# A change to a kernel

A Trainium2 kernel in raw Bass. Each change is traced through the code before it is run; then its result is given, and at the end why.

## The inputs

The reference program's inputs, by name, type and shape:

~~~text
x: float32 [50000, 128]
src: int32 [25000]
dst: int32 [25000]
edge_attr_16: float32 [25000, 16]
L0_gnn_W1: float32 [128, 256]
L0_gnn_b1: float32 [256]
L0_gnn_W2: float32 [256, 128]
L0_gnn_b2: float32 [128]
L1_gnn_w1l: float32 [128, 128]
L1_gnn_b1l: float32 [128]
L1_gnn_w1r: float32 [128, 128]
L1_gnn_w2l: float32 [128, 128]
L1_gnn_b2l: float32 [128]
L1_gnn_w2r: float32 [128, 128]
L2_gnn_lin_w: float32 [3, 128, 128]
L2_gnn_edge_w1: float32 [3, 16, 128]
L2_gnn_edge_b1: float32 [3, 128]
L2_gnn_edge_w2: float32 [3, 128, 128]
L2_gnn_edge_b2: float32 [3, 128]
L2_gnn_bias: float32 [3, 128]
L2_gnn_ln_w: float32 [3, 128]
L2_gnn_ln_b: float32 [3, 128]
L3_gnn_W_in: float32 [128, 128]
L3_gnn_a_src_in: float32 [2, 64]
L3_gnn_a_dst_in: float32 [2, 64]
L3_gnn_b_in: float32 [128]
L3_gnn_W_h: float32 [2, 128, 128]
L3_gnn_a_src_h: float32 [2, 2, 64]
L3_gnn_a_dst_h: float32 [2, 2, 64]
L3_gnn_b_h: float32 [2, 128]
L3_gnn_W_out: float32 [128, 128]
L3_gnn_a_src_out: float32 [2, 64]
L3_gnn_a_dst_out: float32 [2, 64]
L3_gnn_b_out: float32 [128]
~~~

## The kernel

This version passes the check below. Parts that the changes do not touch are left out, as marked.

~~~python
import concourse.bass as bass
from concourse import mybir
from contextlib import ExitStack
P = 128
N = 50000
E = 25000
D = 128
ED = 16
T = -(-E // P)
EP = T * P
QUADS = T // 4
QR = 4 * P
HALF = T // 2
NROW = EP + N
GW = D + 2
BIG = 1.0e30
FAR = 1.0e6
LN_EPS = 1e-5
PLAIN_QUADS = -(-N // QR)
PLAIN_TURNS = PLAIN_QUADS // 2
CARRY_ROW = {1: 0, 2: 32, 3: 64, 4: 96}
# ... lines 22 to 27 stand in the diff
class Steps:
    def __init__(self, sem, order, by=1, start=0, stages=KINDS, turns=QUADS):
        self.sem, self.order, self.by, self.start, self.stages, self.turns = sem, order, by, start, stages, turns
    def at(self, stage, turn, step=None):
        names = self.order.get(self.stages[stage], ())
        before = self.turns * sum(len(self.order.get(k, ())) for k in self.stages[:stage])
        k = 0 if step is None else names.index(step) + 1
        return turn * (self.by * len(names)) + (self.start + self.by * (before + k))
    def last(self, stage, turn, step):
        return self.at(stage, turn, step) - self.by * len(self.order[self.stages[stage]])
class Lagged:
    def __init__(self, sems, order, by=1):
        self.sems, self.order, self.by = sems, order, by
    def sem(self, q):
        return self.sems[q[2]]
    def at(self, q, step):
        m, c, _ = q
        k = self.by * len(self.order)
        return m * k + (c * k + self.by * (self.order.index(step) + 1))
# ... lines 47 to 52 left out
def gnn_program(nc, a, out):
    f32, i32, bf16 = mybir.dt.float32, mybir.dt.int32, mybir.dt.bfloat16
    ALU, ACT, AX = mybir.AluOpType, mybir.ActivationFunctionType, mybir.AxisListType
    ds = bass.ds
    ctx = ExitStack()
    with ctx:
        def sb(name, shape, dt=f32):
            return ctx.enter_context(nc.sbuf_tensor(name, shape, dt))
# ... lines 61 to 72 left out
        ident = sb("ident", [P, P])
        iota_row = sb("iota_row", [P, P])
        eps = sb("eps", [P, 1])
        ones_row, ones_bias = (sb(n, [P, P], bf16) for n in ("ones_row", "ones_bias"))
        w1 = sb("w1", [P, 256])
        w2 = sb("w2", [P, 2, D])
        b1 = sb("b1", [P, 2])
        w1l, w1r, w2l, w2r = (sb(n, [P, D]) for n in ("w1l", "w1r", "w2l", "w2r"))
        b1l = sb("b1l", [P, 1])
# ... lines 82 to 90 left out
        b2_r, b2l_r, lnw_r, lnb_r, gout_r, c2_r = (
            sb(n, [P, D]) for n in ("b2_r", "b2l_r", "lnw_r", "lnb_r", "gout_r", "c2_r"))
        bias_r = sb("bias_r", [P, D])
        rel, deg, wgcn, winv, wl2, dis2, te1, te2, te3, te4 = (
            sb(n, [P, T]) for n in ("rel", "deg", "wgcn", "winv", "wl2", "dis2", "te1", "te2", "te3", "te4"))
        idx_all, idx_l2, idx_dst, idx_x, idx_src = (
# ... lines 97 to 100 left out
        FI4 = sb("FI4", [HALF, 4, 2, P])
# ... lines 102 to 104 left out
        V = sb("V", [HALF, 6, 2, P])
        W4 = sb("W4", [HALF, 4, 2, P])
        HS = sb("HS", [HALF, 4, 2, P])
        ends = sb("ends", [HALF, 2, 12])
# ... lines 109 to 113 left out
        G = sb("G", [P, T, GW])
        NV = sb("NV", [P, 4, T])
        ES = sb("ES", [P, 2, T])
        PT = sb("PT", [P, 4, T])
        idx_slot = sb("idx_slot", [P, 8], i32)
        S = sb("S", [P, 8, P])
        LO = sb("LO", [P, 8, P])
        CR = sb("CR", [P, 2, GW])
# ... lines 122 to 127 stand in the diff
        M = XIN
        U = sb("U", [P, 4, D])
        GN = sb("GN", [P, 4, D])
        UT = sb("UT", [P, QR])
        OT = sb("OT", [P, QR])
        H1T = sb("H1T", [P, 2, QR])
        RO = sb("RO", [P, 4, GW])
        RB = sb("RB", [P, 4, D])
# ... lines 136 to 138 left out
        sd, rs, nb = (sb(n, [P, 4]) for n in ("sd", "rs", "nb"))
# ... lines 140 to 165 left out
        PNB = {k: [lend(11808 + 32 * k + 4 * b, 4) for b in (0, 1)] for k in (1, 2, 3)}
# ... lines 167 to 176 left out
        is_part = lend(2 * ROOM + 9200, 3)
        E8 = lend(2 * ROOM + 9300, 4, 8 * ED)
        node_val, node_src = (lend(2 * ROOM + 10000 + k * 2 * T, T, 2) for k in (0, 1))
# ... lines 180 to 185 stand in the diff
            return t.rearrange("p (j c) -> p j c", j=4)
        F_IN = {"F": [gated(S), gated(LO), gated(H1T), F4[:, :, :]],
                "FO": [gated(S), gated(LO), OWN[:, :, :], RO[:, :, :]]}
        F_HT = [UT, OT]
# ... lines 190 to 192 left out
        PS = ctx.enter_context(nc.psum_tensor("PS", [P, 8, 512], f32))
        def bank(b, w=D, k=4):
            return PS[:, b, 0:k * w].rearrange("p (j c) -> p j c", j=k)
        def sums_of(kind, h, j, w, rows=P):
# ... lines 197 to 207 left out
        def wide(v, n):
            return v.unsqueeze(2).to_broadcast([v.shape[0], v.shape[1], n])
        def on4(v):
            return v.unsqueeze(1).to_broadcast([P, 4, D])
# ... lines 212 to 216 left out
        p_dve = sem("p_dve")
# ... lines 218 to 221 left out
        p_ready = sem("p_ready")
        e_ld = sem("e_ld")
        e_split = Steps(sem("e_split"), {"E": ("high", "rest1", "mid", "rest2", "placed")}, 1, 0, ["E"], QUADS)
# ... lines 225 to 229 left out
        AGG = ("C1", "C2", "S1", "S2", "LA", "LB", "GA", "GZ")
        four = ("t3", "t2", "t1", "t0")
        def steps(name, order, by=1, start=0):
# ... lines 233 to 241 stand in the diff
        xin = steps("xin", {k: ("rows",) for k in ("C2", "S2", "LB", "GZ")}, 16)
        eas = steps("eas", {k: ("attr",) for k in ("LA", "LB")}, 16)
        st_t = steps("st_t", {k: ("table",) for k in KINDS if k != "GZ"}, 16)
        st_x = steps("st_x", {k: ("rows",) for k in ("X", "C2", "S1", "S2", "LB")}, 16)
# ... lines 246 to 265 stand in the diff
        vd2 = steps("vd2", {"LB": ("lnw", "lnb", "x", "stats", "aggr")})
        vd3 = steps("vd3", {"LB": ("rs", "nb")})
        ad2 = steps("ad2", {"LB": ("sd", "g")})
        BEHIND = {"S2": 2, "LB": 2}
# ... lines 270 to 274 left out
        m_v = Steps(sem("m_v"), {"mid": ("es", "max", "maxes", "own", "owns", "power", "weights")}, 1, 0, ["mid"], 0)
        m_a = Steps(sem("m_a"), {"mid": ("exp",)}, 1, 0, ["mid"], 0)
        def lagged(name, order, by=1):
            return Lagged([sem(f"{name}_{b}") for b in (0, 1)], order, by)
# ... lines 279 to 290 left out
        def beside(name, order, by=1, turns=PLAIN_QUADS):
# ... lines 292 to 306 left out
        LAST = QUADS - 1
# ... lines 308 to 315 left out
        def alone(eng, *waits):
            for _, value in waits:
                eng.compute_val(value)
            eng.wait_ge(c_pool, 13)
            for sm, value in waits:
                eng.wait_ge(sm, value)
        def ready(eng, *waits):
            waits = [(c.sem(q), c.at(q, step)) for c, q, step in waits if q is not None]
            if len(waits) == 1:
                eng.wait_ge(*waits[0])
            elif waits:
                alone(eng, *waits)
        LAGS = 3
        def plain_stage(eng, body):
            for i in range(6):
                body(i // 2, i % 2)
            with eng.Fori(3, PLAIN_TURNS - 1) as m:
                for b in (0, 1):
# ... lines 334 to 339 stand in the diff
        def by_fours(eng, body, ahead):
            whole = PLAIN_QUADS // 4
            for k in range(4):
                body(0, k)
# ... lines 344 to 396 left out
                dve.wait_ge(gat[j].sem, gat[j].at(s, LAST, "rows"))
# ... lines 398 to 460 left out
            pe.wait_ge(m_v.sem, m_v.at(0, mid, "own"))
# ... lines 462 to 482 left out
        def _(sp):
# ... lines 484 to 527 left out
                    sp.wait_ge(gat[j].sem, gat[j].at(0, m, "rows"))
# ... lines 529 to 565 left out
            def beside_gathers(s):
                ph = ATTENTION.index(s)
                kind = BESIDE[ph]
                def at(m, k):
                    if isinstance(m, int):
                        return min((4 * m + k) * QR, N - QR)
                    return m * (4 * QR) + k * QR
                def load(m, k):
                    if not isinstance(m, int) or m:
                        used, step = (f_t, "turn") if kind == "F" else (f_v, "sum")
# ... lines 576 to 579 left out
                def store(m, k):
                    if isinstance(m, int) and 4 * m + k == PLAIN_QUADS - 1:
                        sp.wait_ge(f_st[k - 1].sem, f_st[k - 1].at(ph, m, "rows"))
                    sp.wait_ge(f_v.sem, f_v.at(ph, quad_of(m, k), "rows" if kind == "F" else "sum"))
                    if kind == "F":
                        sp.dma_start(plain_rows(TAB[s + 1], at(m, k) + EP), F_OUT[k % 2][:, :, :]).then_inc(f_st[k].sem, 16)
                    else:
                        sp.dma_start(plain_rows(out, at(m, k)), F_SUM[k][:, :, :]).then_inc(f_st[k].sem, 16)
                def step(m, k):
                    here, behind = shifted(m, k, 0), shifted(m, k, 4)
# ... lines 590 to 596 left out
            for s, kind in STAGES[1:]:
# ... lines 598 to 604 left out
                def quad(n):
                    return LAST - n if isinstance(n, int) else n * (-1) + LAST
                def load_attr(n):
# ... lines 608 to 614 stand in the diff
                    sp.dma_start(OWNS[h][:, :, 0:w], quad_rows(OWN_SRC[s], quad(n))).then_inc(own[h].sem, 16)
                def load_x(n):
                    first = isinstance(n, int) and n == 0
                    used = vd2 if kind == "LB" and not first else vd
                    sp.wait_ge(used.sem, used.at(s, n) if first else used.last(s, n, "x"))
                    sp.dma_start(XIN[:, :, :], quad_rows(X_SRC[s], quad(n))).then_inc(xin.sem, 16)
                def store_x(n):
                    if kind in ("C2", "S2", "LB"):
                        made = vd2 if kind == "LB" else vd
                        sp.wait_ge(made.sem, made.at(s, n, "x"))
                        sp.dma_start(quad_rows(X_DST[s], quad(n)), RB[:, :, :]).then_inc(st_x.sem, 16)
                def store(n):
                    astep, rows = {"C2": ("g", GN[:, :, :]), "C1": ("rows", RO[:, :, 0:D]),
                                   "S1": ("rA", RO[:, :, 0:D]), "S2": ("rows", RO[:, :, 0:D]),
                                   "LA": ("rows", RO[:, :, 0:D]), "LB": ("rows", RO[:, :, :]),
                                   "GA": ("rows", RO[:, :, :])}[kind]
                    done = ad_t if kind in ad_t.order else ad
                    sp.wait_ge(done.sem, done.at(s, n, astep))
                    sp.dma_start(quad_rows(TAB[s + 1], quad(n)), rows).then_inc(st_t.sem, 16)
                    if kind == "S1":
                        sp.wait_ge(vd.sem, vd.at(s, n, "rB"))
                        sp.dma_start(quad_rows(X_DST[s], quad(n)), RB[:, :, :]).then_inc(st_x.sem, 16)
                if kind == "LB":
# ... lines 638 to 653 left out
                    for n in (LAST - 2, LAST - 1, LAST):
                        turn(n)
                    store_x(LAST)
# ... lines 657 to 667 stand in the diff
                        load_x(n + 1)
# ... lines 669 to 675 stand in the diff
                            store(k)
                if kind in eas.order:
# ... lines 678 to 806 left out
                    pool.wait_ge(own[b].sem, own[b].at(s, m, "rows"))
# ... lines 808 to 841 left out
        def _(dve):
            v = nc.vector
            count = [0]
            def link(ins):
                count[0] += 1
                ins.then_inc(p_dve, 1)
                dve.wait_ge(p_dve, count[0])
# ... lines 849 to 854 left out
            FI, A, last, cm0, lm1, lm0, lm = FI4[:, 0], A4[:, 0], V[:, 0], V[:, 1], V[:, 2], V[:, 3], V[:, 4]
# ... lines 856 to 895 left out
                last_ = v.scalar_tensor_tensor(W4[:, 3, b], LMB[:, b, :], cb[:, 1, b:b + 1], HS[:, 1, b],
                                               ALU.add, ALU.max)
# ... lines 898 to 905 stand in the diff
                for k in (0, 1):
                    link(v.tensor_tensor(avt, WX[:, l, 0:D], av[2 * l + k], ALU.mult))
                    link(v.tensor_reduce(WX[:, l, D + 2 * k:D + 2 * k + 2], avt.rearrange("p (h c) -> p h c", h=2),
                                         AX.X, ALU.add))
# ... lines 910 to 938 left out
            dve.wait_ge(p_p, 3)
            v.tensor_copy(deg[:, :], PS[:, 0, 0:T])
# ... lines 941 to 946 stand in the diff
            v.memset(relK[:, :], -1.0)
            link(v.tensor_scalar(keep[:, :], relL[:, :], 1.0, None, ALU.is_equal))
            def of_tile(t, j):
                return t.rearrange("p (q j) -> p j q", j=4)[:, j, :]
            for j in (3, 2, 1, 0):
                for i in range(j + 1, 5):
                    row = CARRY_ROW[i]
# ... lines 954 to 1012 left out
            def hidden(q):
                if q is None:
                    return
                ready(dve, (q_p[1], q, "h1b"))
                done(q, 1, v.tensor_scalar(PH1[:, 1, :], PS[:, 2, :], b1[:, 1:2], 0.0, ALU.add, ALU.max))
# ... lines 1018 to 1033 left out
            def rows(q, t):
                if q is None:
                    return
                ready(dve, (q_p[3], q, f"r{t}"), (q_st[f"t{t}"], earlier(q, 1), f"t{t}"))
                done(q, 3, v.tensor_copy(PR[t], pair(6)))
# ... lines 1039 to 1043 left out
                    dve.wait_ge(gat[j].sem, gat[j].at(0, m, "rows"))
# ... lines 1045 to 1057 left out
                dve.wait_ge(ad.sem, ad.at(0, turn_of(q), "sd"))
# ... lines 1059 to 1103 left out
            dve.wait_ge(p_a, 2)
            link(v.reciprocal(wgcn[:, :], te3[:, :]))
            link(v.reciprocal(te4[:, :], te4[:, :]))
# ... lines 1107 to 1112 stand in the diff
                weight = {"C": wgcn, "S": winv}.get(KINDS[s][0])
                dve.wait_ge(agg.sem, agg.at(s, n, "t0") - 2)
                if j == 3:
# ... lines 1116 to 1118 left out
                    firsts = FS[:, h, :].rearrange("p (i c) -> p i c", c=FIRSTS + 32)[:, :, 0]
# ... lines 1120 to 1136 left out
            def messages(s, n, h):
                dve.wait_ge(pd_e.sem, pd_e.at(s, n, "em"))
                for j in (3, 2, 1, 0):
                    dve.wait_ge(gat[j].sem, gat[j].at(s, n, "rows"))
                    t = n * (-4) + (4 * LAST + j)
                    row = G[:, ds(t, 1), 0:D]
                    v.scalar_tensor_tensor(row, row, wl2[:, ds(t, 1)], bank(5)[:, j:j + 1, :],
                                           ALU.mult, ALU.add).then_inc(mprod.sem, 1)
            def step(s, n, ins, name, *meanwhile):
# ... lines 1146 to 1148 left out
                alone(dve, (vd.sem, vd.at(s, n, name)))
            def sums(s, n, x_, k="", w1_=(), w2_=()):
# ... lines 1151 to 1155 left out
                i.then_inc(vd.sem, 1)
                for work in w2_:
                    work()
            def coef(s, n, k="", w1_=()):
# ... lines 1160 to 1165 stand in the diff
            def finish(s, kind, n, h, ahead, turn=0):
                Q4 = n * (-4) + 4 * LAST
                s3, s2, s1, s0 = ahead
                if kind in ONE_BANK:
# ... lines 1170 to 1189 stand in the diff
                    dve.wait_ge(ad.sem, ad.last(s, n, "g"))
# ... lines 1191 to 1205 stand in the diff
                    step(s, n, v.tensor_tensor(U4, A, own4, ALU.add), "comb", s3)
                    dve.wait_ge(xin.sem, xin.at(s, n, "rows"))
                    dve.wait_ge(st_x.sem, st_x.at(s, n))
                    dve.wait_ge(ad.sem, ad.last(s, n, "g"))
# ... lines 1210 to 1222 left out
                    dve.wait_ge(hself.sem, hself.at(s, n, "own"))
                    if kind == "GA":
                        dve.wait_ge(pd.sem, pd.last(s, n, "uT"))
                    step(s, n, v.tensor_tensor(U4, A, own4, ALU.add), "comb", s3)
# ... lines 1227 to 1236 left out
                        step(s, n, v.tensor_tensor(U[:, :, :], U[:, :, :], on4(gout_r[:, :]), ALU.add), "bias")
                        dve.wait_ge(xin.sem, xin.at(s, n, "rows"))
# ... lines 1239 to 1245 left out
            def finish_lb(s, n, h, ahead):
                s3, s2, s1, s0 = ahead
# ... lines 1248 to 1257 left out
                    dve.wait_ge(ad2.sem, ad2.at(s, n - 2, "sd"))
# ... lines 1259 to 1276 left out
                    dve.wait_ge(ad.sem, ad.at(s, n, "sd"))
# ... lines 1278 to 1283 left out
                    dve.wait_ge(xin.sem, xin.at(s, n - 1, "rows"))
# ... lines 1285 to 1299 left out
            def beside_gathers(s):
                ph = ATTENTION.index(s)
                kind = BESIDE[ph]
                def rows(m, k):
                    dve.wait_ge(f_r.sem, f_r.at(ph, quad_of(m, k), "rows"))
                    if not isinstance(m, int) or 4 * m + k > 1:
                        q, b = shifted(m, k, 2)
                        dve.wait_ge(f_st[b].sem, f_st[b].at(ph, q, "rows"))
                    v.tensor_copy(F_OUT[k % 2][:, :, :], pair(2 + 2 * (k % 2))).then_inc(f_v.sem, 1)
                def bias(m, k):
                    dve.wait_ge(f_x[k].sem, f_x[k].at(ph, m, "rows"))
                    v.tensor_tensor(F_X[k], F_X[k], on4(gout_r[:, :]), ALU.add).then_inc(f_v.sem, 1)
                def total(m, k):
                    dve.wait_ge(f_in[k].sem, f_in[k].at(ph, m, "rows"))
                    dve.wait_ge(f_v.sem, f_v.at(ph, quad_of(m, k), "bias"))
# ... lines 1315 to 1317 left out
                def step(m, k):
# ... lines 1319 to 1324 left out
            for s, kind in STAGES:
                if kind == "X":
                    continue
                if kind in ATTENDED:
                    beside_gathers(s)
# ... lines 1330 to 1335 stand in the diff
                    if kind == "LB":
                        finish_lb(s, n, h, ahead)
# ... lines 1338 to 1358 left out
        def _(pe):
# ... lines 1360 to 1362 left out
            def mm(o, l, r, start=True, stop=True):
                return nc.tensor.matmul(o, l, r, start=start, stop=stop)
# ... lines 1365 to 1371 left out
            for b in (0, 1):
                turn(PS[0:HALF, 5, b:b + 1], crow[0:1, HALF * b:HALF * b + HALF])
# ... lines 1374 to 1380 stand in the diff
                i = turn(PS[0:1, 5, HALF * b:HALF * b + HALF], V[:, 2, b, P - 1:P])
            i.then_inc(p_p, 1)
            pe.wait_ge(c_load, LOADED)
            pe.wait_ge(p_ready, 1)
            def turn4(o, rows):
                for j in range(4):
                    i = turn(o[:, P * j:P * j + P], rows[:, j, :])
                return i
            def rows4(o, hT, w):
                for j in range(4):
                    i = mm(o[:, j, :], hT[:, P * j:P * j + P], w)
                return i
# ... lines 1393 to 1404 left out
            def hidden(q, half):
                if q is None:
                    return
                ready(pe, (q_a[1], q, "gT"))
                mm(PS[:, 1 + half], w1[:, P * half:P * half + P], PT1[:, :]).then_inc(q_p[1].sem(q), 1)
# ... lines 1410 to 1435 left out
            def rows(q):
                if q is None:
                    return
                ready(pe, (q_a[3], q, "gT"), (q_v[3], earlier(q, 1), "r8"))
                rows4(pair(6), PT3, WX[:, 0, 0:GW]).then_inc(q_p[3].sem(q), 1)
# ... lines 1441 to 1444 left out
                alone(pe, (e_split.sem, e_split.at(0, turn_of(q), "placed")))
# ... lines 1446 to 1474 left out
            def tile(s, n, h, j, between=None):
# ... lines 1476 to 1481 left out
                        pe.wait_ge(mprod.sem, mprod.at(s, n, "t0"))
# ... lines 1483 to 1487 left out
                        pe.wait_ge(vd.sem, vd.at(s, n, "comb") - 2 * len(vd.order[kind]))
# ... lines 1489 to 1491 left out
                def rows_of(i):
                    if kind in ("LA", "LB"):
                        pe.wait_ge(mprod.sem, mprod.at(s, n, f"t{i}"))
                    elif kind not in ATTENDED:
                        pe.wait_ge(gat[i].sem, gat[i].at(s, n, "rows"))
                    return G[:, ds(n * (-4) + (4 * LAST + i), 1), 0:w].rearrange("p t c -> p (t c)")
                pe.wait_ge(sel.sem, sel.at(s, n, f"t{j}"))
                if j == 3:
# ... lines 1500 to 1502 left out
                    r.then_inc(rsum.sem, 1)
# ... lines 1504 to 1507 left out
            def carries(s, n, h):
# ... lines 1509 to 1511 left out
                pe.wait_ge(carry.sem, carry.at(s, n, "firsts"))
                for i in (3, 2, 1, 0):
                    closes = i == 0 or (i == 1 and kind not in ONE_BANK)
                    r = mm(sums_of(kind, h, i, w), LO[0:high, 4 * h + i, :], CR[0:high, h, 0:w], False, closes)
# ... lines 1516 to 1557 stand in the diff
                    pe.wait_ge(ad.sem, ad.at(s, n, "n"))
                    turn4(PS[:, 6], GN).then_inc(pd.sem, 1)
                elif kind == "GA":
                    for t in ahead:
                        t()
                    pe.wait_ge(vd.sem, vd.at(s, n, "norm"))
                    turn4(PS[:, 4], U).then_inc(pd.sem, 1)
# ... lines 1565 to 1570 stand in the diff
                    pe.wait_ge(done.sem, done.at(s, n, name))
                o, w = (bank(7), linw[:, s - 4, :]) if KINDS[s] == "LA" else (pair(6, GW + 2), WX[:, s - 7, :])
                i = mm(o[:, 3 - j, :], OT[:, P * (3 - j):P * (3 - j) + P], w)
                if j == 0:
                    i.then_inc(pd.sem, 1)
            def tail_turn(s, n):
# ... lines 1577 to 1580 left out
                turn4(PS[:, 6 if KINDS[s] == "LB" else 4], GN).then_inc(pd.sem, 1)
            def tail_rows(s, n):
                pe.wait_ge(ad_t.sem, ad_t.at(s, n, "gT"))
# ... lines 1584 to 1587 left out
            def beside_gathers(s):
# ... lines 1589 to 1592 left out
                    pe.wait_ge(f_in[k].sem, f_in[k].at(ph, m, "rows"))
# ... lines 1594 to 1596 left out
                def rows(m, k):
                    n = quad_of(m, k)
                    pe.wait_ge(f_a.sem, f_a.at(ph, n, "hT"))
                    if not isinstance(m, int) or 4 * m + k > 1:
                        pe.wait_ge(f_v.sem, f_v.at(ph, n - 2, "rows"))
                    rows4(pair(2 + 2 * (k % 2)), F_HT[k % 2], WX[:, ph + 1, 0:GW]).then_inc(f_r.sem, 1)
                def step(m, k):
                    here, behind = shifted(m, k, 0), shifted(m, k, 1)
# ... lines 1605 to 1609 left out
            for s, kind in STAGES:
                if kind == "X":
                    continue
# ... lines 1613 to 1621 stand in the diff
                    behind = BEHIND.get(kind, QUADS)
                    def next_carries():
                        if at < LAST:
# ... lines 1625 to 1674 left out
        def _(act):
            def f(o, i, fn, **kw):
                return nc.scalar.activation(o, i, fn, **kw)
# ... lines 1678 to 1705 left out
            def hidden(q):
                if q is None:
                    return
                ready(act, (q_p[1], q, "h1a"))
                f(PH1[:, 0, :], PS[:, 1, :], ACT.Relu, bias=b1[:, 0:1]).then_inc(q_a[1].sem(q), 1)
# ... lines 1711 to 1780 left out
            def weighted(s, n, *tiles):
                for j in tiles:
                    t = n * (-4) + (4 * LAST + j)
                    for h in (0, 1):
                        row = G[:, ds(t, 1), 64 * h:64 * h + 64].rearrange("p t c -> p (t c)")
                        f(row, row, ACT.Copy, scale=PT[:, h, ds(t, 1)])
                    f(G[:, ds(t, 1), D:GW].rearrange("p t c -> p (t c)"),
                      PT[:, 0:2, ds(t, 1)].rearrange("p h t -> p (t h)"), ACT.Copy).then_inc(mprod.sem, 1)
            def carried(s, n, h, *tiles):
                w = GW if KINDS[s] in ATTENDED else D
                kind = KINDS[s]
                for j in tiles:
                    if j == 3:
                        act.wait_ge(rsum.sem, rsum.at(s, n, "rows"))
                        f(CR[0:FIRSTS, h, 0:w], first_sums(kind, w), ACT.Copy).then_inc(carry.sem, 1)
                    if j == 0:
                        row = CARRY_ROW[4]
                        act.wait_ge(agg.sem, agg.at(s, n, "t0"))
# ... lines 1799 to 1834 stand in the diff
                    sqrts(s, n)
                    ahead(0)
                    if at > 1:
# ... lines 1838 to 1845 left out
                elif kind == "LA":
# ... lines 1847 to 1855 left out
                    f(OT[:, :], PS[:, 6, :], ACT.Relu, scale=lnw_c[:, l:l + 1],
                      bias=lnb_c[:, l:l + 1]).then_inc(ad_t.sem, 1)
# ... lines 1858 to 1882 left out
                elif kind == "GA":
# ... lines 1884 to 1886 left out
                    act.wait_ge(pd.sem, pd.at(s, n, "uT"))
                    f(OT[:, :], PS[:, 4, :], ACT.Relu, bias=gb_c[:, s - 8:s - 7]).then_inc(ad.sem, 1)
                else:
                    ahead(3, 2)
# ... lines 1891 to 1896 stand in the diff
                act.wait_ge(pd.sem, pd.at(s, n, "rows"))
                f(RO[:, :, :], pair(6), ACT.Copy).then_inc(done.sem, 1)
                f(NV[:, :, ds(Q4, 4)].rearrange("p k j -> p j k"), pair(6, GW + 2)[:, :, D:GW + 2],
                  ACT.Copy).then_inc(done.sem, 1)
            def tail_turned(s, n):
                act.wait_ge(pd.sem, pd.at(s, n, "gT"))
                f(OT[:, :], PS[:, 6 if KINDS[s] == "LB" else 4, :], ACT.Copy).then_inc(ad_t.sem, 1)
            def tail_out(s, n):
                if KINDS[s] in ("S2", "LA"):
                    act.wait_ge(st_t.sem, st_t.at(s, n))
                    act.wait_ge(pd.sem, pd.at(s, n, "rows"))
                    f(RO[:, :, 0:D], bank(7), ACT.Copy).then_inc(ad_t.sem, 1)
                else:
                    attention_rows(s, n, ad_t)
            def beside_gathers(s):
# ... lines 1912 to 1914 left out
                def turned(m, k):
                    act.wait_ge(f_t.sem, f_t.at(ph, quad_of(m, k), "turn"))
                    f(F_HT[k % 2][:, :], PS[:, k % 2, :], ACT.Relu, bias=gb_c[:, ph:ph + 1]).then_inc(f_a.sem, 1)
                by_fours(act, turned, 0)
            for s, kind in STAGES:
                if kind == "X":
                    continue
# ... lines 1922 to 1927 stand in the diff
                    def next_tiles(*tiles):
                        for j in tiles:
# ... lines 1930 to 1974 left out
~~~

## The check

Each version is built for the chip and then run in the instruction-level simulator with its race detector on. The run must end, and the outputs must be finite and agree with the reference within bounds. A version can fail by a data race, a semaphore race, a deadlock, NaN or inf, wrong values, a read of memory that it has not written, or a refusal by the build. The simulator fills memory that was never written with NaN and refuses most reads of bytes that still belong to an earlier tile.

## Change 1, to the kernel above

~~~diff
--- before.py
+++ after.py
@@ -22,6 +22,8 @@
 FIRSTS = CARRY_ROW[3] + 1
 BIAS = 32
 ONE_BANK = ('C1', 'C2', 'S1', 'S2', 'LA', 'LB')
+TURNED = ("C1", "S1")
+LEAD = 2
 ATTENDED = ("GA", "GZ")
 PARTS = [(w, e) for w in range(3) for e in range(3)][:8]
 KINDS = ["X", "C1", "C2", "S1", "S2", "LA", "LA", "LB", "GA", "GA", "GA", "GZ"]
@@ -122,6 +124,7 @@
         FS = sb("FS", [P, 2, 3 * FIRSTS + 96])
         relK = sb("relK", [P, T])
         keep = sb("keep", [1, T])
+        relB = sb("relB", [P, T])
         OWN = sb("OWN", [P, 4, GW])
         F4 = sb("F4", [P, 4, GW])
         XIN = sb("XIN", [P, 4, D])
@@ -180,6 +183,7 @@
         e_rest = lend(2 * ROOM + 9300 + 512, 2, 4 * ED)
         LBU = (U[:, :, :], OWN[:, :, 0:D])
         OWNS = (OWN, F4)
+        UTB = (UT[:, :], U[:, :, :].rearrange("p j c -> p (j c)"))
         def gated(t):
             return t[:, :, :].rearrange("p s c -> p (s c)")[:, 0:4 * GW].rearrange("p (j c) -> p j c", j=4)
         def rowwise(t):
@@ -233,9 +237,13 @@
             return Steps(sem(name), order, by, start)
         gat = [steps(f"gat{j}", {k: ("rows",) for k in KINDS}, 16) for j in range(4)]
         sel = steps("sel", {k: four for k in AGG})
-        rsum = steps("rsum", {k: ("rows",) for k in AGG})
+        rsum = steps("rsum", {k: ("rows",) for k in AGG if k not in TURNED})
         agg = steps("agg", {k: ("t0",) for k in AGG}, 1, 2)
-        carry = steps("carry", {k: ("firsts", "t0") for k in AGG})
+        carry = steps("carry", {k: ("firsts", "t0") for k in AGG if k not in TURNED})
+        summed = steps("summed", {k: four for k in TURNED})
+        scaled_own = steps("scaled_own", {"C1": ("own",)})
+        own_turned = steps("own_turned", {"S1": ("oT",)})
+        own_kept = steps("own_kept", {"S1": ("oT",)})
         mprod = steps("mprod", {"LA": four, "LB": four, "GA": ("quad",), "GZ": four}, 1, 4)
         own = [Steps(sem(f"own{b}"), {k: ("rows",) for k in ("C1", "C2", "S1", "S2", "GA", "GZ")}, 16, 0, KINDS,
                      (QUADS + 1 - b) // 2) for b in (0, 1)]
@@ -246,20 +254,20 @@
         st_o = [[sem(f"st_o{h}{j}") for j in range(4)] for h in (0, 1)]
         vd = steps("vd", {
             "X": ("stats", "aggr", "rs", "nb"),
-            "C1": ("own", "comb", "h1b"),
+            "C1": ("h1b",),
             "C2": ("own", "comb", "x", "stats", "aggr", "rs", "nb"),
-            "S1": ("comb", "rB"),
+            "S1": ("rB",),
             "S2": ("comb", "x", "stats", "aggr", "rs", "nb"),
             "LA": ("stats", "aggr", "rs", "nb"),
             "LB": ("stats", "aggr", "rs", "nb"),
             "GA": ("den", "comb", "dene", "rden", "norm"),
             "GZ": ("den", "comb", "dene", "rden", "norm", "bias", "x")})
         pd = steps("pd", {
-            "C1": ("uT", "h1a", "h1b", "rows"), "S1": ("oT", "uT", "hT", "rA", "rB"), "S2": ("gT", "rows"),
+            "C1": ("h1a", "h1b", "rows"), "S1": ("hT", "rA", "rB"), "S2": ("gT", "rows"),
             "LA": ("nT", "rows"), "LB": ("gT", "rows"), "GA": ("uT", "rows")}, 1, 4)
         ad = steps("ad", {
-            "X": ("sd", "g"), "C1": ("uT", "h1a", "rows"), "C2": ("sd", "g"),
-            "S1": ("oT", "uT", "hT", "rA"), "S2": ("sd", "g"),
+            "X": ("sd", "g"), "C1": ("h1a", "rows"), "C2": ("sd", "g"),
+            "S1": ("hT", "rA"), "S2": ("sd", "g"),
             "LA": ("sd", "n"), "LB": ("sd", "n"),
             "GA": ("uT", "rows", "nv")})
         ad_t = steps("ad_t", {"S2": ("gT", "rows"), "LB": ("gT", "rows", "nv"), "LA": ("nT", "rows")})
@@ -334,6 +342,16 @@
                     body(m, b)
             for i in range(2 * PLAIN_TURNS - 2, PLAIN_QUADS + LAGS):
                 body(i // 2, i % 2)
+        def by_quads(eng, body, ahead, behind=0):
+            for n in range(-ahead, 2):
+                body(n, n % 2, n // 2)
+            with eng.Fori(1, LAST // 2 - 1) as m:
+                for b in (0, 1):
+                    body(m * 2 + b, b, m)
+            for n in range(LAST - 2, LAST + 1 + behind):
+                body(n, n % 2, n // 2)
+        def among(n, by=0):
+            return not isinstance(n, int) or 0 <= n + by <= LAST
         def turn_of(q):
             m, c, _ = q
             return m + c if c else m
@@ -608,7 +626,7 @@
                     alone(sp, (pd_e.sem, pd_e.at(s, n) if isinstance(n, int) and n == 0 else pd_e.last(s, n, "rT")))
                     sp.dma_start(eat[:, :], EAT[:, ds(quad(n) * QR, QR)]).then_inc(eas.sem, 16)
                 def load_own(n, h):
-                    used, step = {"S1": (pd, "oT")}.get(kind, (vd, "comb"))
+                    used, step = {"S1": (own_turned, "oT"), "C1": (agg, "t0")}.get(kind, (vd, "comb"))
                     first = isinstance(n, int) and n < 2
                     sp.wait_ge(used.sem, used.at(s, 0) if first else used.at(s, n - 2, step))
                     w = GW if kind in ATTENDED else D
@@ -657,11 +675,13 @@
                     store(LAST - 1)
                     store(LAST)
                     continue
-                lag = {"S2": 2, "LA": 1, "GA": 1}.get(kind, 0)
+                lag = {"C1": 3, "S1": 1, "S2": 2, "LA": 1, "GA": 1}.get(kind, 0)
                 def turn(n, h):
-                    at = n if isinstance(n, int) else 2
+                    at = n if isinstance(n, int) else 3
                     if kind in eas.order and at < LAST - 2:
                         load_attr(n + 3)
+                    if kind == "C1" and at >= lag:
+                        store(n - lag)
                     if kind in own[h].order and at < LAST - 1:
                         load_own(n + 2, h)
                     if kind in xin.order and at < LAST:
@@ -669,7 +689,7 @@
                     store_x(n)
                     if kind == "GZ":
                         return
-                    if at >= lag:
+                    if kind != "C1" and at >= lag:
                         store(n - lag)
                     if at == LAST:
                         for k in range(LAST - lag + 1, LAST + 1):
@@ -898,8 +918,10 @@
             link(last_)
             v.scalar_tensor_tensor(V[:, 1], W4[:, 3], 1.0, W4[:, 2], ALU.add, ALU.subtract)
             link(v.tensor_tensor(V[:, 0], W4[:, 2], W4[:, 1], ALU.subtract))
-            v.tensor_scalar_max(V[:, 2], V[:, 0], 0.0)
+            link(v.tensor_scalar_max(V[:, 2], V[:, 0], 0.0))
+            link(v.scalar_tensor_tensor(ends[:, :, 9:10], V[:, 2, :, P - 1:P], 1.0, ends[:, :, 8:9], ALU.add, ALU.mult))
             v.tensor_copy(V[:, 3], dst2)
+            v.tensor_scalar_add(V[:, 5], ends[:, :, 9:10].to_broadcast([HALF, 2, P]), -1.0)
             v.tensor_copy(V[:, 4], srcraw[:, :, :]).then_inc(p_v, 1)
             dve.wait_ge(c_load, LOADED)
             for l in range(4):
@@ -941,6 +963,7 @@
             v.tensor_copy(rel[:, :], PS[:, 1, 0:T])
             v.tensor_copy(te3[:, :], PS[:, 3, 0:T])
             v.tensor_copy(idx_src[:, :], PS[:, 4, 0:T])
+            v.tensor_copy(relB[:, :], PS[:, 6, 0:T])
             v.tensor_copy(relL[:, :], PS[0:1, 5, 0:T])
             link(v.tensor_scalar(te2[:, :], PS[:, 2, 0:T], -FAR, FAR, ALU.mult, ALU.add))
             link(v.scalar_tensor_tensor(relL[:, :], relL[:, :], 1.0, cont[:, :], ALU.add, ALU.mult))
@@ -1107,6 +1130,8 @@
             link(v.tensor_tensor(wl2[:, :], te4[:, :], te2[:, :], ALU.mult))
             link(v.reciprocal(winv[:, :], deg[:, :]))
             link(v.reciprocal(dis2[:, :], dis2[:, :]))
+            link(v.tensor_copy(te3[:, :], idx_dst[:, :]))
+            link(v.scalar_tensor_tensor(dis2[:, :], te3[:, :], FAR / 2, dis2[:, :], ALU.is_lt, ALU.mult))
             v.memset(te4[:, 0:1], 0.0).then_inc(p_ready, 1)
             def select(s, n, h, j):
                 Q4 = n * (-4) + 4 * LAST
@@ -1160,6 +1185,46 @@
                 dve.wait_ge(ad.sem, ad.at(s, n, "sd" + k))
                 step(s, n, v.reciprocal(rs[:, :], sd[:, :]), "rs" + k, *w1_)
                 v.scalar_tensor_tensor(nb[:, :], mv[:, :, 0], -1.0, rs[:, :], ALU.mult, ALU.mult).then_inc(vd.sem, 1)
+            def select_turned(s, n, h, j):
+                Q4 = n * (-4) + 4 * LAST
+                weight = {"C1": wgcn, "S1": winv}[KINDS[s]]
+                dve.wait_ge(agg.sem, agg.at(s, n, "t0") - 2)
+                v.tensor_scalar(S[:, 4 * h + j, :], iota_row[:, :], rel[:, ds(Q4 + j, 1)], weight[:, ds(Q4 + j, 1)],
+                                ALU.is_equal, ALU.mult).then_inc(sel.sem, 1)
+            def carried_rows(n, h):
+                Q4 = n * (-4) + 4 * LAST
+                v.tensor_tensor(LO[:, 4 * h:4 * h + 4, :], iota_row[:, :].unsqueeze(1).to_broadcast([P, 4, P]),
+                                wide(relB[:, ds(Q4, 4)], P), ALU.is_equal)
+            def sums_turned(s, n, h, more):
+                dve.wait_ge(agg.sem, agg.at(s, n, "t0"))
+                for j in (3, 2, 1, 0):
+                    alone(dve, (summed.sem, summed.at(s, n) if j == 3 else summed.at(s, n, f"t{j + 1}")))
+                    from_ = UTB[1 - h][:, 0:1] if j == 3 else UTB[h][:, P * j + P:P * j + P + 1]
+                    v.scalar_tensor_tensor(UTB[h][:, P * j:P * j + P], LO[:, 4 * h + j, :], from_,
+                                           PS[:, 2 * h, P * j:P * j + P], ALU.mult, ALU.add).then_inc(summed.sem, 1)
+                    more(j)
+            def turned_stage(s, kind):
+                def body(n, h, m):
+                    def more(j):
+                        if among(n, 3):
+                            select_turned(s, n + 3, 1 - h, j)
+                    if among(n, 1):
+                        sums_turned(s, n + 1, 1 - h, more)
+                    if kind == "C1" and among(n):
+                        dve.wait_ge(pd.sem, pd.at(s, n, "h1b"))
+                        v.tensor_scalar(H1T[:, 1, :], PS[:, 6, :], b1[:, 1:2], 0.0, ALU.add,
+                                        ALU.max).then_inc(vd.sem, 1)
+                    if among(n, 3):
+                        carried_rows(n + 3, 1 - h)
+                    if kind == "S1" and among(n):
+                        dve.wait_ge(pd.sem, pd.at(s, n, "rB"))
+                        dve.wait_ge(st_x.sem, st_x.at(s, n))
+                        v.tensor_tensor(RB[:, :, :], bank(4), on4(b2l_r[:, :]), ALU.add).then_inc(vd.sem, 1)
+                for n in (0, 1):
+                    for j in (3, 2, 1, 0):
+                        select_turned(s, n, n, j)
+                    carried_rows(n, n)
+                by_quads(dve, body, 1)
             def aggregated(s, n):
                 dve.wait_ge(agg.sem, agg.at(s, n, "t0"))
                 dve.wait_ge(carry.sem, carry.at(s, n, "t0"))
@@ -1170,20 +1235,11 @@
                     A, U4, own4 = bank(2 * h), U[:, :, :], OWNS[h][:, :, 0:D]
                 else:
                     A, U4, own4 = all_sums(h), by_bank(U[:, :, :]), by_bank(OWNS[h][:, :, 0:D])
-                if kind in ("C1", "C2"):
+                if kind == "C2":
                     dve.wait_ge(own[h].sem, own[h].at(s, turn, "rows"))
                     ins = v.tensor_tensor(own4, own4, wide(dis2[:, ds(Q4, 4)], D), ALU.mult)
                     step(s, n, ins, "own")
-                    if kind == "C1":
-                        dve.wait_ge(pd.sem, pd.last(s, n, "uT"))
                     aggregated(s, n)
-                if kind == "C1":
-                    v.tensor_tensor(U4, A, own4, ALU.add).then_inc(vd.sem, 1)
-                    for work in (s3, s2, s1, s0):
-                        work()
-                    dve.wait_ge(pd.sem, pd.at(s, n, "h1b"))
-                    v.tensor_scalar(H1T[:, 1, :], PS[:, 6, :], b1[:, 1:2], 0.0, ALU.add, ALU.max).then_inc(vd.sem, 1)
-                elif kind == "C2":
                     step(s, n, v.tensor_tensor(U4, A, own4, ALU.add), "comb", s3)
                     dve.wait_ge(xin.sem, xin.at(s, n, "rows"))
                     dve.wait_ge(st_x.sem, st_x.at(s, n))
@@ -1191,15 +1247,6 @@
                     step(s, n, v.tensor_tensor(RB[:, :, :], U[:, :, :], XIN[:, :, :], ALU.add), "x", s2)
                     sums(s, n, RB, "", (s1,), (s0,))
                     coef(s, n)
-                elif kind == "S1":
-                    dve.wait_ge(pd.sem, pd.last(s, n, "uT"))
-                    aggregated(s, n)
-                    v.tensor_copy(U4, A).then_inc(vd.sem, 1)
-                    for work in (s3, s2, s1, s0):
-                        work()
-                    dve.wait_ge(pd.sem, pd.at(s, n, "rB"))
-                    dve.wait_ge(st_x.sem, st_x.at(s, n))
-                    v.tensor_tensor(RB[:, :, :], bank(4), on4(b2l_r[:, :]), ALU.add).then_inc(vd.sem, 1)
                 elif kind == "S2":
                     dve.wait_ge(own[h].sem, own[h].at(s, turn, "rows"))
                     aggregated(s, n)
@@ -1330,6 +1377,9 @@
                     attention_middle(dve, v, link, s)
                     if kind == "GZ":
                         dve.wait_ge(m_v.sem, m_v.at(0, ATTENTION.index(s), "weights"))
+                if kind in TURNED:
+                    turned_stage(s, kind)
+                    continue
                 def quad(n, h, s=s, kind=kind, turn=0):
                     more = not isinstance(n, int) or n < LAST - 1
                     ahead = [(lambda j=j: select(s, n + 2, h, j)) if more else (lambda: None) for j in (3, 2, 1, 0)]
@@ -1374,7 +1424,7 @@
                 i = turn(PS[0:HALF, 6, b:b + 1], brow[0:1, HALF * b + 1:HALF * b + HALF + 1])
             i.then_inc(p_p, 1)
             pe.wait_ge(p_v, 3)
-            for c, t in enumerate((V[:, 1], V[:, 2], FI4[:, 0], V[:, 3], V[:, 4])):
+            for c, t in ((0, V[:, 1]), (1, V[:, 2]), (2, FI4[:, 0]), (3, V[:, 3]), (4, V[:, 4]), (6, V[:, 5])):
                 for b in (0, 1):
                     turn(PS[:, c, HALF * b:HALF * b + HALF], t[:, b, :])
             for b in (0, 1):
@@ -1516,42 +1566,9 @@
                 r.then_inc(agg.sem, 1)
             def finish(s, kind, n, h, m, ahead):
                 t3, t2, t1, t0, carry4 = ahead
-                if kind == "C1":
-                    t3()
-                    pe.wait_ge(vd.sem, vd.at(s, n, "comb"))
-                    turn4(PS[:, 4], U).then_inc(pd.sem, 1)
-                    t2()
-                    t1()
-                    t0()
-                    pe.wait_ge(ad.sem, ad.at(s, n, "uT"))
-                    mm(PS[:, 5, :], w1[:, 0:P], UT[:, :]).then_inc(pd.sem, 1)
-                    mm(PS[:, 6, :], w1[:, P:2 * P], UT[:, :]).then_inc(pd.sem, 1)
-                    carry4()
-                    pe.wait_ge(ad.sem, ad.at(s, n, "h1a"))
-                    pe.wait_ge(vd.sem, vd.at(s, n, "h1b"))
-                    for j in range(4):
-                        for k in (0, 1):
-                            i = mm(bank(7)[:, j, :], H1T[:, k, P * j:P * j + P], w2[:, k, :], k == 0, k == 1)
-                    i.then_inc(pd.sem, 1)
-                elif kind == "C2":
+                if kind == "C2":
                     for t in ahead:
                         t()
-                elif kind == "S1":
-                    pe.wait_ge(own[h].sem, own[h].at(s, m, "rows"))
-                    turn4(PS[:, 5], OWNS[h][:, :, 0:D]).then_inc(pd.sem, 1)
-                    t3()
-                    pe.wait_ge(vd.sem, vd.at(s, n, "comb"))
-                    turn4(PS[:, 4], U).then_inc(pd.sem, 1)
-                    t2()
-                    t1()
-                    t0()
-                    pe.wait_ge(ad.sem, ad.at(s, n, "uT"))
-                    mm(PS[:, 6, :], w1l[:, :], UT[:, :], True, False)
-                    mm(PS[:, 6, :], w1r[:, :], OT[:, :], False, True).then_inc(pd.sem, 1)
-                    carry4()
-                    pe.wait_ge(ad.sem, ad.at(s, n, "hT"))
-                    rows4(bank(7), H1T[:, 0, :], w2l[:, :]).then_inc(pd.sem, 1)
-                    rows4(bank(4), H1T[:, 0, :], w2r[:, :]).then_inc(pd.sem, 1)
                 elif kind == "LA":
                     for t in ahead:
                         t()
@@ -1565,6 +1582,56 @@
                 else:
                     for t in ahead:
                         t()
+            def sums_turned(s, n, h, m):
+                def rows_of(j):
+                    return G[:, ds(n * (-4) + (4 * LAST + j), 1), 0:D].rearrange("p t c -> p (t c)")
+                for j in (3, 2, 1, 0):
+                    pe.wait_ge(sel.sem, sel.at(s, n, f"t{j}"))
+                    pe.wait_ge(gat[j].sem, gat[j].at(s, n, "rows"))
+                    i = mm(PS[:, 2 * h, P * j:P * j + P], rows_of(j), S[:, 4 * h + j, :], j == 3,
+                           KINDS[s] == "S1" and j == 0)
+                if KINDS[s] == "C1":
+                    pe.wait_ge(scaled_own.sem, scaled_own.at(s, n, "own"))
+                    for j in (3, 2, 1, 0):
+                        i = mm(PS[:, 2 * h, P * j:P * j + P], OWNS[h][:, j, 0:D], ident[:, :], False, j == 0)
+                i.then_inc(agg.sem, 1)
+            def turned_stage(s, kind):
+                def hidden(n, h):
+                    pe.wait_ge(summed.sem, summed.at(s, n, "t0"))
+                    if kind == "C1":
+                        mm(PS[:, 5, :], w1[:, 0:P], UTB[h]).then_inc(pd.sem, 1)
+                        mm(PS[:, 6, :], w1[:, P:2 * P], UTB[h]).then_inc(pd.sem, 1)
+                    else:
+                        mm(PS[:, 6, :], w1l[:, :], UTB[h], True, False)
+                        pe.wait_ge(own_kept.sem, own_kept.at(s, n, "oT"))
+                        mm(PS[:, 6, :], w1r[:, :], OT[:, :], False, True).then_inc(pd.sem, 1)
+                def own_turn(n, h, m):
+                    pe.wait_ge(own[h].sem, own[h].at(s, m, "rows"))
+                    turn4(PS[:, 5], OWNS[h][:, :, 0:D]).then_inc(own_turned.sem, 1)
+                def rows(n):
+                    if kind == "C1":
+                        pe.wait_ge(ad.sem, ad.at(s, n, "h1a"))
+                        pe.wait_ge(vd.sem, vd.at(s, n, "h1b"))
+                        for j in range(4):
+                            for k in (0, 1):
+                                i = mm(bank(7)[:, j, :], H1T[:, k, P * j:P * j + P], w2[:, k, :], k == 0, k == 1)
+                        i.then_inc(pd.sem, 1)
+                    else:
+                        pe.wait_ge(ad.sem, ad.at(s, n, "hT"))
+                        rows4(bank(7), H1T[:, 0, :], w2l[:, :]).then_inc(pd.sem, 1)
+                        pe.wait_ge(vd.sem, vd.at(s, n))
+                        rows4(bank(4), H1T[:, 0, :], w2r[:, :]).then_inc(pd.sem, 1)
+                def body(n, h, m):
+                    if among(n):
+                        hidden(n, h)
+                    if among(n, LEAD):
+                        sums_turned(s, n + LEAD, h, m + 1)
+                    if kind == "S1" and among(n, 1):
+                        own_turn(n + 1, 1 - h, m + h)
+                    if among(n):
+                        rows(n)
+                for n in range(-LEAD, QUADS):
+                    body(n, n % 2, n // 2)
             def late_rows(s, n, j):
                 if j == 3:
                     done, name = (ad_t, "nT") if KINDS[s] == "LA" else (ad, "uT")
@@ -1613,9 +1680,13 @@
                 pe.wait_ge(vd.sem, vd.at(s, 0))
                 pe.wait_ge(ad.sem, ad.at(s, 0))
                 pe.wait_ge(ad_t.sem, ad_t.at(s, 0))
+                pe.wait_ge(summed.sem, summed.at(s, 0))
                 if kind in ATTENDED:
                     beside_gathers(s)
                     attention_turns(pe, turn, s)
+                if kind in TURNED:
+                    turned_stage(s, kind)
+                    continue
                 def quad(n, h, m, s=s, kind=kind):
                     at = n if isinstance(n, int) else 2
                     edge = kind in ("LA", "LB")
@@ -1799,36 +1870,12 @@
                         f(CR[row:row + 1, 1 - h, 0:w], sums_of(kind, h, j, w, 1), ACT.Copy).then_inc(carry.sem, 1)
             def finish(s, kind, n, h, ahead):
                 late = not isinstance(n, int) or n > 0
-                def out_rows():
-                    act.wait_ge(st_t.sem, st_t.at(s, n))
-                    act.wait_ge(pd.sem, pd.at(s, n, "rA" if kind == "S1" else "rows"))
-                    f(RO[:, :, 0:D], bank(7), ACT.Copy).then_inc(ad.sem, 1)
                 if kind == "C2":
                     ahead(3, 2, 1)
                     sqrts(s, n)
                     ahead(0)
                     act.wait_ge(st_t.sem, st_t.at(s, n))
                     scaled(s, n, ACT.Relu)
-                elif kind == "C1":
-                    ahead(3)
-                    act.wait_ge(pd.sem, pd.at(s, n, "uT"))
-                    f(UT[:, :], PS[:, 4, :], ACT.Copy).then_inc(ad.sem, 1)
-                    ahead(2)
-                    act.wait_ge(pd.sem, pd.at(s, n, "h1a"))
-                    f(H1T[:, 0, :], PS[:, 5, :], ACT.Relu, bias=b1[:, 0:1]).then_inc(ad.sem, 1)
-                    ahead(1, 0)
-                    out_rows()
-                elif kind == "S1":
-                    act.wait_ge(pd.sem, pd.at(s, n, "oT"))
-                    f(OT[:, :], PS[:, 5, :], ACT.Copy).then_inc(ad.sem, 1)
-                    ahead(3)
-                    act.wait_ge(pd.sem, pd.at(s, n, "uT"))
-                    f(UT[:, :], PS[:, 4, :], ACT.Copy).then_inc(ad.sem, 1)
-                    ahead(2)
-                    act.wait_ge(pd.sem, pd.at(s, n, "hT"))
-                    f(H1T[:, 0, :], PS[:, 6, :], ACT.Relu, bias=b1l[:, 0:1]).then_inc(ad.sem, 1)
-                    ahead(1, 0)
-                    out_rows()
                 elif kind == "S2":
                     at = n if isinstance(n, int) else 2
                     ahead(3)
@@ -1891,6 +1938,39 @@
                     if not isinstance(n, int) or n < LAST - 1:
                         weighted(s, n + 2, 3, 2, 1, 0)
                     ahead(1, 0)
+            def turned_stage(s, kind):
+                def out_rows(n):
+                    act.wait_ge(st_t.sem, st_t.at(s, n))
+                    act.wait_ge(pd.sem, pd.at(s, n, "rA" if kind == "S1" else "rows"))
+                    f(RO[:, :, 0:D], bank(7), ACT.Copy).then_inc(ad.sem, 1)
+                def scale_own(n, h, m):
+                    Q4 = n * (-4) + 4 * LAST
+                    act.wait_ge(own[h].sem, own[h].at(s, m, "rows"))
+                    for j in range(4):
+                        row = OWNS[h][:, j, 0:D]
+                        i = f(row, row, ACT.Copy, scale=dis2[:, ds(Q4 + j, 1)])
+                    i.then_inc(scaled_own.sem, 1)
+                def body_c1(n, h, m):
+                    if among(n, -1):
+                        out_rows(n - 1)
+                    if among(n):
+                        act.wait_ge(pd.sem, pd.at(s, n, "h1a"))
+                        f(H1T[:, 0, :], PS[:, 5, :], ACT.Relu, bias=b1[:, 0:1]).then_inc(ad.sem, 1)
+                    if among(n, 3):
+                        scale_own(n + 3, 1 - h, m + 1 + h)
+                def body_s1(n, h, m):
+                    if among(n):
+                        act.wait_ge(pd.sem, pd.at(s, n, "hT"))
+                        f(H1T[:, 0, :], PS[:, 6, :], ACT.Relu, bias=b1l[:, 0:1]).then_inc(ad.sem, 1)
+                    if among(n, 1):
+                        act.wait_ge(own_turned.sem, own_turned.at(s, n + 1, "oT"))
+                        f(OT[:, :], PS[:, 5, :], ACT.Copy).then_inc(own_kept.sem, 1)
+                    if among(n):
+                        out_rows(n)
+                if kind == "C1":
+                    by_quads(act, body_c1, 3, 1)
+                else:
+                    by_quads(act, body_s1, 1)
             def attention_rows(s, n, done):
                 Q4 = n * (-4) + 4 * LAST
                 act.wait_ge(st_t.sem, st_t.at(s, n))
@@ -1922,6 +2002,9 @@
                 if kind in ATTENDED:
                     beside_gathers(s)
                     attention_exp(act, f, s)
+                if kind in TURNED:
+                    turned_stage(s, kind)
+                    continue
                 def quad(n, h, s=s, kind=kind):
                     at = n if isinstance(n, int) else 1
                     edge = kind in ("LA", "LB")
~~~

### Trace

1. Hunks in order.
- Constants TURNED and LEAD.
- New SBUF tile `relB` [P,T], 784 B per partition.
- UTB pairs UT with flattened U, 512 fp32 each.
- rsum and carry lose C1 and S1. summed, scaled_own, own_turned and own_kept are new with start 0. vd, pd and ad lose the combine and transpose steps.
- `by_quads` and `among` are new.
- SP: own-buffer release, store lag 3 for C1 and 1 for S1, `at` becomes 3.
- DVE setup: ends[9], V[:,5], relB, masked dis2.
- DVE: turned stage over S, LO, UTB, H1T and RB, with PSUM banks 0/2, 6 and 4.
- PE setup: V[:,5] transposed into bank 6.
- PE: turned stage on banks 0/2, 5, 6, 7, 4.
- ACT: turned stage on H1T, OT, RO, OWN/F4.

2. Loop trips. T=196, QUADS=49, LAST=48. `by_quads` runs python n up to 1, then Fori(1, 23), so n=2..45, then 46..48. With behind=1, n=49 does only `out_rows(48)`, since `among(49)` is false. `scale_own(n + 3, 1 - h, m + 1 + h)` at n=-3 (h=1, m=-2) is quad 0, buffer 0, turn 0; at n=5 (h=1, m=2) it is quad 8, buffer 0, turn 4. `own_turn(n + 1, 1 - h, m + h)` agrees likewise. The indices hold.

3. Are the PSUM sums legal? `mm(PS[:, 2 * h, ...], rows_of(j), S[...], j == 3, ...)` starts once, at column block 3. That clears the written-bits of the whole bank, so blocks 2, 1 and 0 overwrite first, and C1's own rows then accumulate with start False. One bank, one group: correct by the Trainium skill's PSUM page. Out is [D, rows], matching UTB. The DVE sum has LO and a [P,1] scalar in SBUF and one PSUM tensor, which is legal.

4. Can PE overwrite bank 2h while DVE still reads quad n? `hidden(n, h)` waits `summed.at(s, n, "t0")` before `sums_turned(n+2)`. That wait closes it. UTB[h] being rewritten by quad n+2 while `hidden(n)` reads it: DVE waits agg of n+2, which PE increments after hidden(n), and matmuls complete in program order.

5. C1 banks 5, 6, 7. `rows(n)` waits ad h1a (value 2n+1 above base), which ACT increments after `out_rows(n-1)`, so bank 7 is drained. It also waits h1b, so hidden(n+1) may reuse 5 and 6. H1T: ACT's out_rows(n-1) waits for PE rows(n-1) before h1a(n). Ordered.

6. S1. Bank 5: hidden(n) waits own_kept(n) before own_turn(n+1). Bank 4: `pe.wait_ge(vd.sem, vd.at(s, n))` means rB of n-1 is done. OT: ACT rewrites it after own_turned(n+1), which follows hidden(n) on PE. Bank 7 again goes through hT. Nothing open here.

7. Deadlock in C1? At turn n, SP stores n-3, then loads own n+2 after agg(n). PE makes agg(n) in body n-2, needing scaled_own(n) from ACT body n-3, whose rows SP loaded at turn n-2 after agg(n-2). out_rows(n-2) needs store(n-3), issued at the head of turn n before the load. Every link points back in time; no cycle.

8. SP's `at = n if isinstance(n, int) else 3` asserts that the register loop begins at n ≥ 3. That loop's lines are left out; a start at n=2 would call store(-1). It cannot be decided here.

9. dis2: linked after te3 was consumed by wgcn. ACT now reads it; `memset(te4...).then_inc(p_ready)` follows those links, and PE waits p_ready. Whether every ACT path lies behind that is in omitted lines, though the X work fed by PE does. ends[9] is linked before V[:,5] reads it, and V[:,2] before that. relB is copied with its neighbours under a later link.

10. LO within DVE. The stage opens: four selects of quad 0, `carried_rows(0, 0)`, four selects of quad 1, `carried_rows(1, 1)`. Then `by_quads(dve, body, 1)` runs body(-1), whose first work is sums_turned(0). Its j=3 instruction reads `LO[:, 4 * h + j, :]`, slot 3, written by carried_rows(0,0). Which wait covers that write? `carried_rows` has no `then_inc`. `agg.at(s, 0, "t0")` comes from PE after sel t0 of quad 0, incremented before carried_rows(0,0) was issued. `alone(dve, (summed.sem, summed.at(s, 0)))` asks for summed's value at the stage start: 0 in C1, and C1's total in S1. The c_pool wait concerns Pool. No semaphore orders this pair.

11. Does the queue order close step 10? The Trainium skill's VectorE page says that a same-engine read after write is not made safe by the DRAIN. It also says one intervening DVE op removed the effect in its measurement; here five stand between, so silicon would probably be right. The check, however, runs a race detector, and this kernel puts `link` or `alone` between its dependent DVE pairs. For later quads the pair is covered: sums(1) waits summed(0,t0), issued after carried_rows(1,1), and sums(3) waits summed(2,t0), after carried_rows(3). Only the first j=3 of each turned stage is bare; j=2 waits for summed t3, which follows.

12. The same instruction reads `UTB[1 - h][:, 0:1]`, for h=0 the first column of U. In C1 the printed code has no earlier write of U; the removed code wrote U before PE read it. A -1 in relB gives LO=0, but 0 times an unwritten NaN is still NaN. Setup and X-stage lines are left out, and one may write U. In S1, C2 has written it.

13. Weighing: schedules, banks and counts hold. The riskiest access is the first `scalar_tensor_tensor` of C1, with an LO operand that no semaphore orders and a U column with no visible writer. The unordered LO write rests on printed lines alone, so it ranks first; the U read ranks second because hidden lines may settle it. The likely outcome is a race report on LO; a detector that accepts queue order, together with an earlier write of U, would let it pass.

Verdict before the run: it fails with a data race (chance of passing: 38 in 100).

### Result

The version failed with a data race.

~~~text
RaceCondition: Single-core race (core 0)
WRITE(dis2) without proper synchronization with prior op READ(dis2) which is Activation instruction #2013, but this WRITE is only synchronized with Activation instructions through #2012.
Prior Instruction I-28459 : ACT Activation wait:S[own0]>=16 out=[dt.float32@OWN_set:[[520, 128], [1, 128]]] in=[dt.float32@OWN_set:[[520, 128], [1, 128]], 0, dt.float32@dis2_set+192:[[196, 128], [1, 1]], 0] func=ActivationFunctionType.Copy 
Current Instruction I-15379 : DVE Reciprocal wait:S[p_dve]>=95 out=[dt.float32@dis2_set:[[196, 128], [1, 196]]] in=[dt.float32@dis2_set:[[196, 128], [1, 196]]]  update:S[p_dve]++1
~~~

## Trying a fix

Step 9 left this open. The prior ACT instruction reads `dis2` at column 192, which is 4 * LAST: `scale_own` for quad 0, waiting only for `own0` at 16. The DVE Reciprocal, waiting `p_dve` at 95, writes `dis2` afterwards and is ordered behind ACT through #2012, not the read #2013. The change moved this scaling from DVE, where queue and links ordered it, to ACT, with no wait for DVE. ACT needs one wait covering the masked `dis2`. The first C1 `sel` increment follows its `link`; `p_ready` may be counted in left-out lines, so `sel` is the safer choice. The same opening lacks order or a value in steps 10 and 12: `carried_rows(0, 0)` follows the last select, and C1 reads an unwritten-looking column of `U`. Both are mended before select t0.

~~~diff
--- before.py
+++ after.py
@@ -1222,7 +1222,10 @@
                         v.tensor_tensor(RB[:, :, :], bank(4), on4(b2l_r[:, :]), ALU.add).then_inc(vd.sem, 1)
                 for n in (0, 1):
-                    for j in (3, 2, 1, 0):
+                    select_turned(s, n, n, 3)
+                    if kind == "C1" and n == 0:
+                        v.memset(UTB[1][:, 0:1], 0.0)
+                    carried_rows(n, n)
+                    for j in (2, 1, 0):
                         select_turned(s, n, n, j)
-                    carried_rows(n, n)
                 by_quads(dve, body, 1)
             def aggregated(s, n):
@@ -1969,4 +1972,5 @@
                         out_rows(n)
                 if kind == "C1":
+                    act.wait_ge(sel.sem, sel.at(s, 0, "t3"))
                     by_quads(act, body_c1, 3, 1)
                 else:
~~~

ACT now reads `dis2` only after its last linked write. The first selects need only the primed `agg` counts, so the wait closes no cycle. PE waits for `sel` t0 before `agg`, so DVE's wait on `agg` now also covers `LO` and the zeroed column. No total changes. Likely remaining risks are a hidden reader of `U` from the X stage, the left-out SP loop start of step 8, and another fault beyond this early stop. Together they leave the result about even. Chance of passing: 57 in 100.

The patched version failed with a data race.

~~~text
RaceCondition: Single-core race (core 0)
WRITE(LO) without proper synchronization with prior op READ(LO) which is DVE instruction #4533, but this WRITE is only synchronized with DVE instructions through #4531.
Prior Instruction I-15423 : DVE TensorScalarPtr wait:S[summed]>=3 out=[dt.float32@UT_set:[[512, 128], [1, 128]]] in=[dt.float32@LO_set:[[1024, 128], [1, 128]], dt.float32@UT_set+128:[[512, 128], [1, 1]], dt.float32@PS_set:[[4096, 128], [1, 128]]] op0=AluOpType.mult reverse0=False op1=AluOpType.add reverse1=False apply_transpose=False is_tensor_scalar_addr=False is_scalar_tensor_tensor=True is_tensor_tensor_scan=False negate_second_output=False  update:S[summed]++1
[cut]
~~~

### A second try, on top of the first

The run shows the `dis2` fault gone and another, which it hid, now showing. In body(-1) `sums_turned` handles quad 0, and its j=0 instruction is the prior read, DVE #4533: it waits `summed` at 3 and reads column 128 of `UT`. Counting back through the interleaved selects, t1 is #4531, the one that wait covered. After t0 come the select for j=0 and then, with no wait, `carried_rows(n + 3, 1 - h)`, which overwrites LO slots 0 to 3, among them the slot t0 still reads. No later quad's opening helps, and the S1 branch is the same. The change's `carried_rows` line brought it in. The write needs the t0 increment of quad n + 1; a wait directly before that call mends both kinds. At the openings the previous stage's reads are already behind DVE's wait for h1b.

~~~diff
--- before.py
+++ after.py
@@ -1216,4 +1216,5 @@
                                         ALU.max).then_inc(vd.sem, 1)
                     if among(n, 3):
+                        alone(dve, (summed.sem, summed.at(s, n + 1, "t0")))
                         carried_rows(n + 3, 1 - h)
                     if kind == "S1" and among(n):
~~~

The wait counts all four sums of the quad that last read these LO slots, so the overwrite is ordered. DVE itself made those increments earlier, so no cycle arises, and no total changes. The next reader stays covered by the following quad's `summed` wait. The body's other rewritten buffers recount as ordered. What remains is the left-out SP loop start, the stage borders and values that no run has yet reached. Chance of passing: 66 in 100.

The patched version passed the check.

The run confirms both orders together: ACT behind `sel` t3 and the `LO` overwrite behind `summed` t0 (not run on a chip). It cures the reported races; ACT now scales only after the first select. No run shows that a chip would meet the `LO` fault: the engine's queue is in order and one select already stands between that read and the overwrite, so the second wait may only satisfy the check. The second try's sentence on the openings is too broad: DVE's wait for h1b covers only the stage after C1. After S1 it is the wait for rB, and at S1's own opening the printed reads of `LO` in C2 are PE's, behind `agg`. The reordered opening and the `memset` were never run alone, so neither is proven needed; the `memset` guesses at left-out writers of `U`.

## Why change 1 failed

The rule comes from the Trainium skill's architecture page: engines run independently and order only through semaphores. `link` orders DVE with itself only. In the passing kernel DVE scaled the rows itself, `v.tensor_tensor(own4, own4, wide(dis2[:, ds(Q4, 4)], D), ALU.mult)`, after its linked `dis2` writes. Without a wait ACT can scale by a `dis2` not yet inverted or masked. A chip could give wrong rows whenever ACT runs ahead (not run).

The second fault follows the check's rule, as the message shows it: a DVE write after a DVE read of the same bytes needs an explicit drain between them or a wait that covers the read, through its own increment or one that is ordered after it. Before the change the printed reader of `LO` in these stages was PE, in `carries`, whose `agg` increment DVE waited for. The change made DVE the reader, so `agg` no longer shows that the read is over; `summed` does.

The trace in hindsight. Right outcome, wrong cause: steps 10 and 13 chose `LO`; the first message names `dis2`. Step 9 reached the right lines but left them to omitted code. Its "though the X work fed by PE does" is false: ACT #2013 ran before the Reciprocal, which precedes the memset's increment, so ACT's earlier work did not depend on it.

Step 11's "Only the first j=3 of each turned stage is bare" speaks of the read after write alone; no step looks at the write after read on `LO`, which the run of the first try reported. The read after write of step 10 was never reported: the first try reordered it before any run got there.

The pass closes step 8's doubt, which rests on left-out lines. It does not settle step 12: the patched version zeroes that column of `U` first, so whether a left-out line writes it stays open.

To carry over. When work moves to another engine, list every operand it reads, constants set up late included, and find a wait on the new engine that covers each writer; the old engine's own order no longer does. Then do the same for whoever next overwrites what it reads, even on the same engine.
